# A change to a kernel

A Trainium2 kernel in Tile for eight cores. Each change is traced through the code before it is run; then its result is given, and at the end why.

## The inputs

From the reference program:

~~~python
kernel_name = 'mk_flamingo_gated_d1_seqx_r4_3bbf6c'
~~~

The reference program's inputs, by name, type and shape, before any split over the cores:

~~~text
x: bfloat16 [16, 256, 256]
ctx_1024: bfloat16 [16, 256, 256]
g_xattn: bfloat16 [1]
g_ffn: bfloat16 [1]
L0_xattn_Wq: bfloat16 [256, 256]
L0_xattn_bq: bfloat16 [256]
L0_xattn_Wk: bfloat16 [256, 256]
L0_xattn_bk: bfloat16 [256]
L0_xattn_Wv: bfloat16 [256, 256]
L0_xattn_bv: bfloat16 [256]
L0_xattn_Wo: bfloat16 [256, 256]
L0_xattn_bo: bfloat16 [256]
L0_ffn_w_router: bfloat16 [256, 8]
L0_ffn_w1: bfloat16 [8, 256, 512]
L0_ffn_w3: bfloat16 [8, 256, 512]
L0_ffn_w2: bfloat16 [8, 512, 256]
L0_ffn_ws1: bfloat16 [256, 512]
L0_ffn_ws3: bfloat16 [256, 512]
L0_ffn_ws2: bfloat16 [512, 256]
~~~

## The kernel

This version passes the check below.

~~~python
import math
from concourse import mybir
import concourse.bass as bass
dt = mybir.dt
AF = mybir.ActivationFunctionType
ALU = mybir.AluOpType
AX = mybir.AxisListType
BF, F32 = dt.bfloat16, dt.float32
CAP = 128.0
UNSAFE_SQ = (4.0 * 60.0) ** 2
NTANH = 2
WARM = {"w0": (6, 512)}
COLD = (0, 1, 2, 3, 4, 5, 6, 7, 8, 14)
ENG = {'H00': 'v', 'H01': 'a', 'H02': 'a', 'H03': 'a', 'H04': 'v', 'H05': 'a', 'H06': 'a', 'H07': 'a', 'H10': 'a', 'H11': 'a', 'H12': 'a', 'H13': 'v', 'H14': 'a', 'H15': 'v', 'H16': 'a', 'H17': 'a', 'Wk': 'a', 'Wq': 'a', 'Wv': 'v', 'ct0': 'a', 'ct1': 'a', 'ga00': 'aa', 'ga01': 'aa', 'ga10': 'aa', 'ga11': 'aa', 'gt00': 'a', 'gt01': 'a', 'gt10': 'a', 'gt11': 'a', 'kp00': 'a', 'kp01': 'a', 'kp10': 'a', 'kp11': 'v', 'pc0': 'v', 'pc1': 'v', 'pc2': 'v', 'pc3': 'v', 'qp00h0': 'a', 'qp00h1': 'a', 'qp01h0': 'v', 'qp01h1': 'v', 'qp1h0': 'v', 'qp1h1': 'a', 'xt00': 'v', 'xt01': 'v', 'xt1': 'v'}
ORDER = """
w0 ct0 Wk ct0 Wq xl00 xl00 Wk ct1 Wq bias xl01 xl00 bias xt00 kp00 ct1 xt00 xl01 gates qp00h0 kp00 xl11 qp00h0 kp01 kp10
Wv gates kp01 gates xl01 qp00h0 kp10 xl10 qp00h1 S0 kp11 qp00h1 Wv xr01 xl11 S1 xt01 qp00h1 vp0 xt01 qp01h1 S0 kp11 S2
vp0 qp01h1 S1 vp0 vp1 qp01h1 qp01h0 S3 xr00 S2 S3 PV0 PV1 qp01h0 vp1 xl10 PV2 S7 Wo PV3 xl11 qp01h0 xr10 S4 xl10 vp1 nm0
xt1 xr11 S7 S6 bounds pa0 PV7 xt1 Wo qp1h0 S4 pa0 S5 S6 qp1h0 PV4 pb0 qp1h0 qp1h1 bounds PV6 pb0 bounds S5 qp1h1 pb0 S9
PV5 S12 nm1 pa1 S9 PV9 qp1h1 S8 S12 pa1 pb1 pb0 S10 bounds S8 pb1 pc0 S11 pb1 S10 bounds S14 PV10 pc0 pb1 bounds PV8 pc0
S11 pc1 pc0 pc1 PV11 S13 S14 S13 nm2 pc1 pc1 S15 S15 pa2 rt0 PV12 pa2 rt0 sg01 sg01 rt0 PV15 gb00 gb00 gb00 gb00 sg01
gb01 gb01 PV14 ga00 rt0 ga00 ga00 PV13 sg00 sg00 nm3 gb01 gb01 pa3 G00 sg00 gt00 pb2 pa3 G00 G01 gt00 gt01 pb3 G00 ga01
rt0 G01 gt01 gs0 G01 pb2 gs0 G02 H00 pb3 pb2 ga01 H01 pb2 ga01 G03 G02 H00 pc2 G02 sh0 pc2 G03 pb3 pb3 H01 pc3 pc2 C00
G03 pc3 pc2 C01 pc3 pc3 rt1 bounds G05 rt1 G04 bounds fl1 rt1 G05 H02 gb10 G05 gb11 G04 H02 G04 sg11 G06 H05 sg11 G06
gb11 fl1 sg11 H05 H03 gb10 G07 G06 gb10 fl1 H03 G07 gb11 rt1 gb10 gb11 G07 H04 fl0 C02 ga10 sg10 H04 fl0 ga10 ga10 gt11
fl0 rt1 sg10 C03 C04 gt11 H06 C05 sg10 G11 H06 G11 ga11 ga11 G11 ga11 gs1 H07 G10 H07 gs1 G10 G12 G12 H11 gt10 G10 G13
C06 gt10 G12 C07 H10 G15 G13 G13 H11 H12 H10 G14 sh1 H13 FIN0 C10 G15 G14 G15 G14 H12 C11 H13 G16 H14 G16 G16 H14 G17
C12 C13 G17 G17 H15 C14 H15 H16 H16 H17 C15 H17 C16 C17
"""
def input_shard_spec():
    ax = ("core_a", "core_b", "hbm")
    return {"x": (ax, None, None), "ctx_1024": (ax, None, None)}
def kernel(tc, ins, outs):
    nc = tc.nc
    x, ctx, out = ins["x"], ins["ctx_1024"], outs[0]
    w = {k[3:]: v for k, v in ins.items() if k.startswith("L0_")}
    with (
        tc.sbuf_pool(name="cst", bufs=1) as C,
        tc.sbuf_pool(name="wk", bufs=3) as W,
        tc.sbuf_pool(name="wr", bufs=1) as WR,
        tc.psum_pool(name="ps2", bufs=2) as P2,
        tc.psum_pool(name="ps3", bufs=3) as P3,
        tc.psum_pool(name="ps1", bufs=1) as P1,
    ):
        ones = C.tile([128, 128], BF, name="ones")
        nc.vector.memset(ones[:], 1.0)
        zrow = C.tile([128, 512], BF, name="zrow")
        nc.vector.memset(zrow[:], 0.0)
        ident = C.tile([128, 128], BF, name="ident")
        nc.gpsimd.affine_select(out=ident[:], in_=ones[:], compare_op=ALU.is_equal, fill=0.0, base=0,
                                pattern=[[-1, 128]], channel_multiplier=1)
        mhalf = C.tile([128, 2], F32, name="mhalf")
        nc.vector.memset(mhalf[:], -0.5)
        wn = {nm: C.tile([128, 2, 256], BF, name=nm + "_n") for nm in ("Wk", "Wq", "Wv", "Wo")}
        x_sb = C.tile([128, 2, 2, 256], BF, name="x_sb")
        c_sb = C.tile([128, 2, 2, 256], BF, name="c_sb")
        def ldw(eng, nm):
            eng.dma_start(out=wn[nm][:], in_=w["xattn_" + nm][:, :].rearrange("(t p) d -> p t d", p=128))
        def ldc(eng, b):
            eng.dma_start(out=c_sb[:, b], in_=ctx[b].rearrange("(t p) d -> p t d", p=128))
        def ldx(eng, g):
            eng.dma_start(out=x_sb[:, g], in_=x[:, g * 128:(g + 1) * 128, :].rearrange("b p d -> p b d"))
        bqr = C.tile([1, 256], BF, name="bqr")
        bvb = C.tile([128, 256], BF, name="bvb")
        bob = C.tile([128, 256], BF, name="bob")
        gx = C.tile([128, 2], BF, name="gx")
        wr = C.tile([128, 2, 8], BF, name="wr")
        ldx(nc.sync, 0)
        ldc(nc.scalar, 0)
        ldw(nc.sync, "Wk")
        ldw(nc.scalar, "Wq")
        warm = C.tile([128, 2], F32, name="warm")
        nc.scalar.activation(warm[:], mhalf[:], AF.Exp)
        nc.sync.dma_start(out=bqr[:], in_=w["xattn_bq"][None, :])
        ldw(nc.sync, "Wv")
        nc.sync.dma_start(out=bvb[:], in_=w["xattn_bv"][None, :].to_broadcast([128, 256]))
        ldc(nc.sync, 1)
        ldx(nc.sync, 1)
        nc.sync.dma_start(out=gx[:, 0:1], in_=ins["g_xattn"][None, :].to_broadcast([128, 1]))
        nc.sync.dma_start(out=gx[:, 1:2], in_=ins["g_ffn"][None, :].to_broadcast([128, 1]))
        ldw(nc.sync, "Wo")
        nc.sync.dma_start(out=bob[:], in_=w["xattn_bo"][None, :].to_broadcast([128, 256]))
        nc.sync.dma_start(out=wr[:], in_=w["ffn_w_router"][:, :].rearrange("(k p) e -> p k e", p=128))
        w1 = C.tile([128, 9, 2, 512], BF, name="w1")
        w3 = C.tile([128, 9, 2, 512], BF, name="w3")
        w2 = C.tile([128, 9, 4, 256], BF, name="w2")
        ws1, ws3, ws2 = w1[:, 8], w3[:, 8], w2[:, 8]
        nc.sync.dma_start(out=ws1, in_=w["ffn_ws1"][:, :].rearrange("(k p) h -> p k h", p=128))
        nc.sync.dma_start(out=ws3, in_=w["ffn_ws3"][:, :].rearrange("(k p) h -> p k h", p=128))
        nc.sync.dma_start(out=ws2, in_=w["ffn_ws2"][:, :].rearrange("(k p) d -> p k d", p=128))
        for e in range(8):
            nc.sync.dma_start(out=w1[:, e], in_=w["ffn_w1"][e].rearrange("(k p) h -> p k h", p=128))
            nc.sync.dma_start(out=w3[:, e], in_=w["ffn_w3"][e].rearrange("(k p) h -> p k h", p=128))
            nc.sync.dma_start(out=w2[:, e], in_=w["ffn_w2"][e].rearrange("(k p) d -> p k d", p=128))
        pm = P1.tile([128, 512], F32, name="pm", tag="o")
        def warm_pe(n, cols=512):
            for _ in range(n):
                nc.tensor.matmul(pm[:, 0:cols], ones[:], zrow[:, 0:cols], start=True, stop=True)
        V = C.tile([128, 2, 2, 16, 17], BF, name="V")
        nc.gpsimd.memset(V[:, :, :, :, 16:17], 1.0)
        hb = C.tile([128, 8], BF, name="hb")
        with nc.allow_low_precision("sums of zeros and a single one"):
            nc.vector.tensor_reduce(hb[:], ident[:].rearrange("p (j d) -> p j d", d=16), axis=AX.X, op=ALU.add)
        mcol = C.tile([128, 2], F32, name="mcol")
        nc.vector.tensor_reduce(mcol[:], hb[:].rearrange("p (i r) -> p r i", r=2), axis=AX.X, op=ALU.add)
        ltri = C.tile([128, 128], BF, name="ltri")
        nc.gpsimd.affine_select(out=ltri[:], in_=ones[:], compare_op=ALU.is_gt, fill=0.0, base=0,
                                pattern=[[1, 128]], channel_multiplier=-1)
        iota1 = C.tile([128, 128], BF, name="iota1")
        nc.gpsimd.iota(iota1[:], pattern=[[1, 128]], base=1, channel_multiplier=0, allow_small_or_imprecise_dtypes=True)
        bcol = C.tile([128, 2], F32, name="bcol")
        tg = C.tile([128, 2], F32, name="tg")
        rare = []
        def wk():
            return WR if rare else W
        def pmt(shape, dtype, name):
            if not rare:
                return P3.tile(shape, dtype, name=name, tag="m")
            flat = rare[0][:, 0:math.prod(shape[1:])]
            if len(shape) == 2:
                return flat
            return flat.rearrange("p (a b) -> p a b", a=shape[1])
        def tr(dst, src):
            if rare:
                nc.tensor.matmul(dst, src, ident[:], start=True, stop=True)
            else:
                nc.tensor.transpose(dst, src, ident[:])
        def copy(eng, dst, src):
            if eng == "a":
                nc.scalar.copy(dst, src)
            else:
                nc.vector.tensor_copy(dst, src)
        tbo = C.tile([128, 256], F32, name="tbo")
        tg3 = C.tile([128, 3], F32, name="tg3")
        wT = {nm: C.tile([128, 2, 256], BF, name=nm + "_T") for nm in wn}
        wkT, wqT, wvT, woT = (wT[nm] for nm in ("Wk", "Wq", "Wv", "Wo"))
        def warm(n, cols):
            warm_pe(n, cols)
            yield
        def wtrans(nm, eng):
            pt = pmt([128, 2, 2, 128], BF, name="pt")
            for k in range(2):
                for r in range(2):
                    tr(pt[:, k, r, :], wn[nm][:, r, k * 128:(k + 1) * 128])
            yield
            src = pt[:].rearrange("p k r f -> p k (r f)")
            if nm == "Wo":
                nc.vector.tensor_scalar(woT[:], src, tg[:, 0:1], None, ALU.mult)
            else:
                copy(eng, wT[nm][:], src)
            yield
        def ctrans(b, eng):
            pt = pmt([128, 2, 2, 128], BF, name="pt")
            for t in range(2):
                for k in range(2):
                    tr(pt[:, k, t, :], c_sb[:, b, t, k * 128:(k + 1) * 128])
            yield
            copy(eng, cT[:, b], pt[:].rearrange("p k r f -> p k (r f)"))
            yield
        def bias():
            for h in range(2):
                nc.tensor.matmul(pm[:, h:h + 1], bqr[:, h * 128:(h + 1) * 128], ones[0:1, 0:1], start=True, stop=True)
            yield
            nc.vector.tensor_copy(bcol[:], pm[:, 0:2])
            yield
        def gates():
            nc.scalar.activation(tg[:], gx[:], AF.Tanh)
            yield
            for i, s in enumerate((1.0 / 3.0, 1.0 / 6.0, 2.0 / 3.0)):
                nc.gpsimd.tensor_scalar(tg3[:, i:i + 1], tg[:, 1:2], s, None, ALU.mult)
            yield
            nc.gpsimd.tensor_scalar(tbo[:], bob[:], tg[:, 0:1], None, ALU.mult)
            yield
        def resid(g, b):
            nc.gpsimd.tensor_tensor(xb[:, g, b, :], tbo[:], x_sb[:, g, b, :], ALU.add)
            yield
        def layernorm(src, dst):
            st = wk().tile([128, 6], F32, name="st", tag="st")
            mv = wk().tile([128, 2], F32, name="mv", tag="mv", bufs=4)
            nc.vector.bn_stats(st[:], src)
            nc.vector.bn_aggr(mv[:], st[:])
            ve = wk().tile([128, 1], F32, name="ve", tag="ve")
            nc.vector.tensor_scalar(ve[:], mv[:, 1:2], 1e-5, None, ALU.add)
            yield
            rs = wk().tile([128, 1], F32, name="rs", tag="rs", bufs=4)
            nc.gpsimd.tensor_tensor(rs[:], ve[:], mhalf[:, 0:1], ALU.pow)
            yield
            nc.vector.tensor_scalar(dst, src, mv[:, 0:1], rs[:], ALU.subtract, ALU.mult)
            yield
        def xln(g, b):
            yield from layernorm(x_sb[:, g, b], xn[:, g, b])
        kT = C.tile([128, 2, 2, 256], BF, name="kT")
        qr = C.tile([128, 2, 2, 256], BF, name="qr")
        qT = C.tile([128, 2, 2, 2, 2, 128], BF, name="qT")
        xn = C.tile([128, 2, 2, 256], BF, name="xn")
        cT = C.tile([128, 2, 2, 256], BF, name="cT")
        xnT = C.tile([128, 2, 2, 256], BF, name="xnT")
        def kproj(b, h, eng):
            pp = pmt([128, 256], F32, name="pp")
            for k in range(2):
                nc.tensor.matmul(pp[:], wkT[:, k, h * 128:(h + 1) * 128], cT[:, b, k, :], start=k == 0, stop=k == 1)
            yield
            copy(eng, kT[:, b, h], pp[:])
            yield
        def vproj(b):
            pp = pmt([128, 2, 256], F32, name="pp")
            for t in range(2):
                for k in range(2):
                    nc.tensor.matmul(pp[:, t, :], cT[:, b, k, t * 128:(t + 1) * 128], wvT[:, k, :], start=k == 0, stop=k == 1)
            yield
            for t in range(2):
                nc.vector.tensor_tensor(V[:, b, t, :, 0:16], pp[:, t].rearrange("p (h d) -> p h d", d=16),
                                        bvb[:].rearrange("p (h d) -> p h d", d=16), ALU.add)
                yield
        def xtrans(g, bs, eng):
            n = len(bs)
            pt = pmt([128, 2, n * 128], BF, name="pt")
            for i, b in enumerate(bs):
                for k in range(2):
                    tr(pt[:, k, i * 128:(i + 1) * 128], xn[:, g, b, k * 128:(k + 1) * 128])
            yield
            copy(eng, xnT[:, g, :, bs[0] * 128:(bs[0] + n) * 128], pt[:])
            yield
        def qproj(g, bs, h, eng):
            n = len(bs) * 128
            cols = slice(bs[0] * 128, bs[0] * 128 + n)
            pp = pmt([128, n], F32, name="pp")
            for k in range(2):
                nc.tensor.matmul(pp[:], wqT[:, k, h * 128:(h + 1) * 128], xnT[:, g, k, cols], start=k == 0, stop=k == 1)
            yield
            if eng == "a":
                nc.scalar.activation(qr[:, g, h, cols], pp[:], AF.Identity, bias=bcol[:, h:h + 1])
            else:
                nc.vector.tensor_scalar(qr[:, g, h, cols], pp[:], bcol[:, h:h + 1], None, ALU.add)
            yield
            for par in range(2):
                nc.vector.tensor_scalar(qT[:, g, par, h].rearrange("p b t -> p (b t)")[:, cols], qr[:, g, h, cols],
                                        mcol[:, par:par + 1], None, ALU.mult)
            yield
        x2 = C.tile([128, 2, 2, 256], F32, name="x2")
        xb = C.tile([128, 2, 2, 256], F32, name="xb")
        xn2 = C.tile([128, 2, 2, 256], BF, name="xn2")
        xn2T = C.tile([128, 2, 2, 256], BF, name="xn2T")
        pos, pTs = {}, {}
        def S(j, keep_warm):
            g, b, h, ip = j // 8, (j // 4) % 2, (j // 2) % 2, 2 * (j % 2)
            ps = P2.tile([128, 2, 2, 2, 128], F32, name="ps", tag="s")
            if keep_warm:
                nc.tensor.matmul(ps[:, 0].rearrange("p a b c -> p (a b c)"), ones[:], zrow[:], start=True, stop=True)
            for kc in range(2):
                for i in range(2):
                    r = 32 * (ip + i)
                    nc.tensor.matmul(ps[:, i, kc], kT[r:r + 32, b, h, kc * 128:(kc + 1) * 128],
                                     qT[r:r + 32, g, :, h, b, :], start=True, stop=True)
            yield
            pT = wk().tile([128, 2, 2, 2, 128], BF, name="pT", tag="pT", bufs=4)
            nc.scalar.activation(pT[:], ps[:], AF.Exp, scale=0.25)
            pTs[j] = pT
            yield
        def PV(j):
            b, h, ip = (j // 4) % 2, (j // 2) % 2, 2 * (j % 2)
            if j // 4 not in pos:
                pos[j // 4] = P1.tile([128, 16, 17], F32, name="po", tag="o")
            po, pT = pos[j // 4], pTs[j]
            for i in range(2):
                for par in range(2):
                    hd = h * 8 + 2 * (ip + i) + par
                    for kc in range(2):
                        nc.tensor.matmul(po[:, hd, :], pT[:, i, kc, par, :], V[:, b, kc, hd, :], start=kc == 0, stop=kc == 1)
            yield
        ons, oTs = {}, {}
        def norm(u):
            po = pos[u]
            rec = wk().tile([128, 16], F32, name="rec", tag="rec")
            nc.vector.reciprocal(rec[:], po[:, :, 16])
            on = wk().tile([128, 256], BF, name="on", tag="on")
            nc.vector.tensor_tensor(on[:].rearrange("p (h d) -> p h d", d=16), po[:, :, 0:16],
                                    rec[:].unsqueeze(2).to_broadcast([128, 16, 16]), ALU.mult)
            ons[u] = on
            yield
        def post1a(u):
            g, b = u // 2, u % 2
            on = ons[u]
            pt = pmt([128, 256], BF, name="pt")
            for k in range(2):
                tr(pt[:, k * 128:(k + 1) * 128], on[:, k * 128:(k + 1) * 128])
            yield
            oT = wk().tile([128, 256], BF, name="oT", tag="oT")
            nc.vector.tensor_copy(oT[:], pt[:])
            oTs[u] = oT
            yield
        def post1b(u):
            g, b = u // 2, u % 2
            oT = oTs[u]
            pw = pmt([128, 256], F32, name="pw")
            for k in range(2):
                nc.tensor.matmul(pw[:], oT[:, k * 128:(k + 1) * 128], woT[:, k, :], start=k == 0, stop=k == 1)
            yield
            nc.vector.tensor_tensor(x2[:, g, b, :], pw[:], xb[:, g, b, :], ALU.add)
            yield from layernorm(x2[:, g, b, :], xn2[:, g, b, :])
        lgs = [C.tile([128, 2, 8], F32, name=f"lg{g}") for g in range(2)]
        def post2(u, eng):
            g, b = u // 2, u % 2
            pt2 = pmt([128, 2, 128], BF, name="pt2")
            for k in range(2):
                tr(pt2[:, k, :], xn2[:, g, b, k * 128:(k + 1) * 128])
            yield
            copy(eng, xn2T[:, g, :, b * 128:(b + 1) * 128], pt2[:])
            yield
            pl = pmt([128, 8], F32, name="pl")
            for k in range(2):
                nc.tensor.matmul(pl[:], xn2T[:, g, k, b * 128:(b + 1) * 128], wr[:, k, :], start=k == 0, stop=k == 1)
            yield
            nc.vector.tensor_copy(lgs[g][:, b, :], pl[:])
            yield
        M = C.tile([128, 2, 2, 8], BF, name="M")
        cwb = C.tile([128, 2, 2, 8], BF, name="cwb")
        rks = [C.tile([128, 2, 8], F32, name=f"rk{g}") for g in range(2)]
        cw2 = C.tile([128, 2, 9], F32, name="cw2")
        onr = C.tile([128, 2, 256], BF, name="onr")
        csort = C.tile([128, 2, 8], F32, name="csort")
        ctop = C.tile([128, 8], F32, name="ctop")
        etab = C.tile([128, 9], F32, name="etab")
        turns = C.tile([1, 1], dt.int32, name="turns")
        code = C.tile([1, 2], dt.int32, name="code")
        codes = [None, None]
        frac = C.tile([128, 9], F32, name="frac")
        nc.gpsimd.iota(frac[:], pattern=[[1, 9]], base=0, channel_multiplier=0, allow_small_or_imprecise_dtypes=True)
        unsafe = C.tile([1, 1], F32, name="unsafe")
        def bounds():
            sqk = C.tile([128, 2, 2, 256], BF, name="sqk")
            sqq = C.tile([128, 2, 2, 256], BF, name="sqq")
            for b in range(2):
                nc.gpsimd.tensor_tensor(sqk[:, b], kT[:, b], kT[:, b], ALU.mult)
                yield
            for g in range(2):
                nc.gpsimd.tensor_tensor(sqq[:, g], qr[:, g], qr[:, g], ALU.mult)
                yield
            pb = pmt([128, 2, 8, 8], F32, name="pb")
            for i, sq in enumerate((sqk, sqq)):
                for j in range(8):
                    nc.tensor.matmul(pb[:, i, j, :], sq[:, j // 4, (j // 2) % 2, (j % 2) * 128:(j % 2 + 1) * 128], hb[:], start=True, stop=True)
            yield
            mk = wk().tile([128, 2], BF, name="mk", tag="mk")
            nc.vector.tensor_reduce(mk[:], pb[:].rearrange("p i j h -> p i (j h)"), axis=AX.X, op=ALU.max)
            yield
            pk = pmt([1, 2, 128], F32, name="pk")
            for i in range(2):
                nc.tensor.matmul(pk[:, i, :], mk[:, i:i + 1], ident[:], start=True, stop=True)
            yield
            kk = wk().tile([1, 2], F32, name="kk", tag="kk")
            nc.vector.tensor_reduce(kk[:], pk[:], axis=AX.X, op=ALU.max)
            nc.vector.tensor_scalar(unsafe[:], kk[:, 0:1], kk[:, 1:2], UNSAFE_SQ, ALU.mult, ALU.is_gt)
            nc.vector.tensor_scalar(unsafe[:], unsafe[:], 4.0, None, ALU.mult)
            yield
        def flags(g):
            pn = pmt([128, 8], F32, name="pn")
            for b in range(2):
                nc.tensor.matmul(pn[:], ones[:], M[:, g, b, :], start=b == 0, stop=b == 1)
            yield
            nc.vector.scalar_tensor_tensor(csort[:, g], frac[:, 0:8], 1.0 / 16.0, pn[:], ALU.mult, ALU.add)
            cf = wk().tile([1, 9], F32, name="cf", tag="cf")
            nc.vector.tensor_scalar(cf[:, 0:8], csort[0:1, g], CAP + 0.75, None, ALU.is_gt)
            nc.vector.tensor_copy(cf[:, 8:9], unsafe[:])
            cs = wk().tile([1, 1], F32, name="cs", tag="cs")
            nc.vector.tensor_reduce(cs[:], cf[:], axis=AX.X, op=ALU.add)
            nc.vector.tensor_copy(code[:, g:g + 1], cs[:])
            yield
            codes[g] = nc.values_load(code[0:1, g:g + 1], min_val=0, max_val=12)
            yield
        def run(gen):
            for _ in gen:
                pass
        def overflow(g):
            nc.vector.max(ctop[:], csort[:, g])
            sel = wk().tile([128, 8, 8], F32, name="sel", tag="sel")
            nc.vector.tensor_tensor(sel[:], csort[:, g].unsqueeze(1).to_broadcast([128, 8, 8]),
                                    ctop[:].unsqueeze(2).to_broadcast([128, 8, 8]), ALU.is_equal)
            nc.vector.tensor_tensor(sel[:], sel[:], frac[:, 0:8].unsqueeze(1).to_broadcast([128, 8, 8]), ALU.mult)
            nc.vector.tensor_reduce(etab[:, 0:8], sel[:], axis=AX.X, op=ALU.add)
            tmp = wk().tile([128, 2, 8], F32, name="tmp", tag="tmp")
            nc.vector.scalar_tensor_tensor(tmp[:], rks[g][:], CAP, cwb[:, g], ALU.is_gt, ALU.mult)
            nc.vector.tensor_scalar(cw2[:, :, 0:8], tmp[:], tg3[:, 2:3], None, ALU.mult)
            nc.vector.tensor_copy(turns[:], code[:, g:g + 1])
        def redo(g, big):
            kf = kT[:].rearrange("p b h t -> p (b h t)")
            vf, of = V[:].rearrange("p b k h d -> p (b k h d)"), onr[:].rearrange("p b d -> p (b d)")
            qf, hbf = qr[:, g].rearrange("p h t -> p (h t)"), wk().tile([128, 8], F32, name="hbf", tag="ex")
            nc.vector.tensor_copy(hbf[:], hb[:])
            with tc.For_i(0, 2) as b:
                ps, pt = rare[0][:, 0:256], rare[0][:, 256:512].rearrange("p (k f) -> p k f", k=2)
                with tc.For_i(0, 2) as h:
                    po = big[:, 0, 0:17]
                    kh = wk().tile([128, 256], BF, name="kh", tag="kh", bufs=1)
                    qh = wk().tile([128, 128], BF, name="qh", tag="qh", bufs=1)
                    vh = wk().tile([128, 2, 136], BF, name="vh", tag="vh", bufs=1)
                    oh = wk().tile([128, 128], F32, name="oh", tag="oh", bufs=1)
                    nc.vector.tensor_copy(kh[:], kf[:, bass.ds(h * 256 + b * 512, 256)])
                    nc.vector.tensor_copy(qh[:], qf[:, bass.ds(h * 256 + b * 128, 128)])
                    for k in range(2):
                        nc.vector.tensor_copy(vh[:, k], vf[:, bass.ds(h * 136 + b * 544 + k * 272, 136)])
                    with tc.For_i(0, 8) as j:
                        q1 = wk().tile([128, 128], BF, name="q1", tag="q1", bufs=1)
                        nc.vector.tensor_scalar(q1[:], qh[:], hbf[:, bass.ds(j, 1)], None, ALU.mult)
                        nc.tensor.matmul(ps, q1[:], kh[:], start=True, stop=True)
                        mx = wk().tile([128, 1], F32, name="mx", tag="mx")
                        nc.vector.tensor_reduce(mx[:], ps, axis=AX.X, op=ALU.max)
                        nc.vector.tensor_scalar(mx[:], mx[:], -0.25, None, ALU.mult)
                        pe = wk().tile([128, 256], BF, name="pe", tag="on")
                        nc.scalar.activation(pe[:], ps, AF.Exp, bias=mx[:], scale=0.25)
                        for k in range(2):
                            tr(pt[:, k], pe[:, k * 128:(k + 1) * 128])
                        pT = wk().tile([128, 2, 128], BF, name="pTr", tag="oT")
                        nc.vector.tensor_copy(pT[:], pt)
                        v1 = wk().tile([128, 2, 17], BF, name="v1", tag="v1", bufs=1)
                        nc.vector.tensor_copy(v1[:], vh[:, :, bass.ds(j * 17, 17)])
                        for k in range(2):
                            nc.tensor.matmul(po, pT[:, k], v1[:, k], start=k == 0, stop=k == 1)
                        rec = wk().tile([128, 1], F32, name="rec", tag="rec")
                        nc.vector.reciprocal(rec[:], po[:, 16:17])
                        nc.vector.tensor_scalar(oh[:, bass.ds(j * 16, 16)], po[:, 0:16], rec[:], None, ALU.mult)
                    nc.vector.tensor_copy(of[:, bass.ds(h * 128 + b * 256, 128)], oh[:])
            for b in range(2):
                u = 2 * g + b
                ons[u] = onr[:, b]
                run(post1a(u))
                run(post1b(u))
                run(post2(u, "v"))
            run(route(g))
            nc.vector.tensor_scalar(cw2[:, :, 0:8], cwb[:, g], tg3[:, 2:3], None, ALU.mult)
            nc.vector.tensor_copy(cw2[:, :, 8:9], tg3[:, 0:1].unsqueeze(1).to_broadcast([128, 2, 1]))
            nc.vector.tensor_copy(etab[:], frac[:])
            nc.vector.memset(turns[:], 9)
            nc.vector.memset(accs[g][:], 0.0)
        def dense(g, i, big):
            w1f, w3f = (wt[:].rearrange("p e k h -> p (e k h)") for wt in (w1, w3))
            w2f, cwf = w2[:].rearrange("p e c d -> p (e c d)"), cw2[:].rearrange("p t e -> p (t e)")
            py2 = rare[0][:].rearrange("p (t f) -> p t f", t=2)
            eint = wk().tile([1, 1], dt.int32, name="eint", tag="eint")
            nc.vector.tensor_copy(eint[:], etab[0:1, bass.ds(i, 1)])
            e = nc.tensor.value_load(eint[0:1, 0:1], min_val=0, max_val=8)
            ev = nc.vector.value_load(eint[0:1, 0:1], min_val=0, max_val=8)
            hs = wk().tile([128, 4, 256], BF, name="hs", tag="hs")
            for cp in range(2):
                p = big[:].rearrange("p w (c f) -> p w c f", c=2)
                for wi, wf in enumerate((w1f, w3f)):
                    for ci in range(2):
                        c = cp * 2 + ci
                        for k in range(2):
                            nc.tensor.matmul(p[:, wi, ci, :], wf[:, bass.ds(e * 1024 + (k * 512 + c * 128), 128)], xn2T[:, g, k, :],
                                             start=k == 0, stop=k == 1)
                run(act_mul(hs[:, cp * 2:cp * 2 + 2, :], p[:, 0], p[:, 1], [128, 2, 256], False, None))
            for t in range(2):
                py = py2[:, t]
                for c in range(4):
                    nc.tensor.matmul(py, hs[:, c, t * 128:(t + 1) * 128], w2f[:, bass.ds(e * 1024 + c * 256, 256)], start=c == 0, stop=c == 3)
                nc.vector.scalar_tensor_tensor(x2[:, g, t, :], py, cwf[:, bass.ds(ev + t * 9, 1)], x2[:, g, t, :], ALU.mult, ALU.add)
        def route(g):
            lg, rk = lgs[g], rks[g]
            m8 = wk().tile([128, 2, 8], F32, name="m8", tag="m8")
            for b in range(2):
                nc.vector.max(m8[:, b, :], lg[:, b, :])
            nc.vector.tensor_tensor(M[:, g], lg[:], m8[:, :, 1:2].to_broadcast([128, 2, 8]), ALU.is_ge)
            df = wk().tile([128, 2, 8], F32, name="df", tag="df")
            nc.vector.tensor_tensor(df[:], lg[:], m8[:, :, 0:1].to_broadcast([128, 2, 8]), ALU.subtract)
            yield
            pr = pmt([128, 2, 8], F32, name="pr")
            nc.tensor.matmul(pr[:, 0, :], ltri[:], M[:, g, 0, :], start=True, stop=True)
            nc.tensor.matmul(pr[:, 1, :], ltri[:], M[:, g, 1, :], start=True, stop=False)
            nc.tensor.matmul(pr[:, 1, :], ones[:], M[:, g, 0, :], start=False, stop=True)
            yield
            nc.vector.scalar_tensor_tensor(rk[:], pr[:], 1.0, M[:, g], ALU.add, ALU.mult)
            yield
            ex = wk().tile([128, 2, 8], F32, name="ex", tag="ex")
            nc.scalar.activation(ex[:], df[:], AF.Exp)
            yield
            sm = wk().tile([128, 2], F32, name="sm", tag="sm")
            nc.vector.tensor_reduce(sm[:], ex[:], axis=AX.X, op=ALU.add)
            rc = wk().tile([128, 2], F32, name="rc", tag="rc")
            nc.vector.reciprocal(rc[:], sm[:])
            nc.vector.tensor_tensor(ex[:], ex[:], M[:, g], ALU.mult)
            nc.vector.tensor_tensor(cwb[:, g], ex[:], rc[:].unsqueeze(2).to_broadcast([128, 2, 8]), ALU.mult)
            yield
        def act_mul(h_out, p1, p3, shape, tanh_form, scal):
            sl = wk().tile(shape, BF, name="sl", tag="sl")
            if tanh_form:
                nc.scalar.activation(sl[:], p1, AF.Tanh, scale=0.5)
                yield
                u = wk().tile(shape, BF, name="u", tag="u")
                nc.vector.scalar_tensor_tensor(u[:], sl[:], 1.0, p1, ALU.add, ALU.mult)
                sl = u
            else:
                nc.scalar.activation(sl[:], p1, AF.Silu)
                yield
            if scal is None:
                nc.vector.tensor_tensor(h_out, p3, sl[:], ALU.mult)
            else:
                nc.vector.scalar_tensor_tensor(h_out, p3, scal, sl[:], ALU.mult, ALU.mult)
            yield
        accs, hss = {}, {}
        def SG1(g, cp, tanh_form):
            if g not in hss:
                hss[g] = wk().tile([128, 4, 256], BF, name="hs", tag="hs")
            hs = hss[g]
            p = P2.tile([128, 2, 2, 256], F32, name="p", tag="s")
            for wi, wt in enumerate((ws1, ws3)):
                for ci in range(2):
                    c = cp * 2 + ci
                    for k in range(2):
                        nc.tensor.matmul(p[:, wi, ci, :], wt[:, k, c * 128:(c + 1) * 128], xn2T[:, g, k, :],
                                         start=k == 0, stop=k == 1)
            yield
            yield from act_mul(hs[:, cp * 2:cp * 2 + 2, :], p[:, 0], p[:, 1], [128, 2, 256], tanh_form, tg3[:, 1:2] if tanh_form else tg3[:, 0:1])
        def SG2(g, acc=None):
            if acc is None:
                acc = (P1 if g else P3).tile([128, 2, 256], F32, name="acc", tag="mo"[g])
                accs[g] = acc
            hs = hss[g]
            for t in range(2):
                for c in range(4):
                    nc.tensor.matmul(acc[:, t, :], hs[:, c, t * 128:(t + 1) * 128], ws2[:, c, :], start=t + c == 0, stop=False,
                                     skip_group_check=True)
            yield
        Gs = [C.tile([128, 2, 8, 128], BF, name=f"G{g}") for g in range(2)]
        GTs = [C.tile([128, 8, 2, 128], BF, name=f"GT{g}") for g in range(2)]
        xgs = [C.tile([128, 2, 2, 512], BF, name=f"xg{g}") for g in range(2)]
        csls = [C.tile([128, 8], F32, name=f"csl{g}") for g in range(2)]
        def Gbuild(g, hf):
            for e in range(4 * hf, 4 * hf + 4):
                for t in range(2):
                    nc.vector.tensor_scalar(Gs[g][:, t, e, :], iota1[:], rks[g][:, t, e:e + 1], None, ALU.is_equal)
                yield
        def gather(g, hf, eng):
            px = P2.tile([128, 2, 512], F32, name="px", tag="s")
            for k in range(2):
                for t in range(2):
                    nc.tensor.matmul(px[:, k, :], xn2[:, g, t, k * 128:(k + 1) * 128],
                                     Gs[g][:, t, 4 * hf:4 * hf + 4, :].rearrange("p e r -> p (e r)"), start=t == 0, stop=t == 1)
            yield
            for k in range(2):
                copy(eng[k], xgs[g][:, hf, k], px[:, k])
                yield
        def gslot(g, ntanh):
            pc = pmt([128, 8], F32, name="pc")
            for e in range(8):
                for t in range(2):
                    nc.tensor.matmul(pc[:, e:e + 1], Gs[g][:, t, e, :], cwb[:, g, t, e:e + 1], start=t == 0, stop=t == 1)
            yield
            if ntanh:
                nc.vector.tensor_scalar(csls[g][:, 0:ntanh], pc[:, 0:ntanh], tg3[:, 0:1], None, ALU.mult)
            nc.vector.tensor_scalar(csls[g][:, ntanh:8], pc[:, ntanh:8], tg3[:, 2:3], None, ALU.mult)
            yield
        def gtrans(g, hf, eng):
            pg = pmt([128, 4, 2, 128], BF, name="pg")
            for e in range(4):
                for t in range(2):
                    tr(pg[:, e, t, :], Gs[g][:, t, 4 * hf + e, :])
            yield
            copy(eng, GTs[g][:, 4 * hf:4 * hf + 4], pg[:])
            yield
        hts, yss = {}, {}
        def G1(g, e, tanh_form):
            p = P2.tile([128, 2, 4, 128], F32, name="p", tag="s")
            for wi, wt in enumerate((w1[:, e], w3[:, e])):
                for c in range(4):
                    for k in range(2):
                        nc.tensor.matmul(p[:, wi, c, :], wt[:, k, c * 128:(c + 1) * 128],
                                         xgs[g][:, e // 4, k, (e % 4) * 128:(e % 4 + 1) * 128], start=k == 0, stop=k == 1)
            yield
            h = wk().tile([128, 4, 128], BF, name="h", tag="h")
            hts[g, e] = h
            yield from act_mul(h[:], p[:, 0], p[:, 1], [128, 4, 128], tanh_form, None)
        def G2(g, e, eng):
            h = hts[g, e]
            py = pmt([128, 256], F32, name="py")
            for c in range(4):
                nc.tensor.matmul(py[:], h[:, c, :], w2[:, e, c, :], start=c == 0, stop=c == 3)
            yield
            ys = wk().tile([128, 256], BF, name="ys", tag="ys")
            if eng == "a":
                nc.scalar.mul(ys[:], py[:], csls[g][:, e:e + 1])
            else:
                nc.vector.tensor_scalar(ys[:], py[:], csls[g][:, e:e + 1], None, ALU.mult)
            yss[g, e] = ys
            yield
        def SC(g, e):
            for t in range(2):
                nc.tensor.matmul(accs[g][:, t, :], GTs[g][:, e, t, :], yss[g, e][:], start=False, stop=e == 7 and t == 1, skip_group_check=True)
            yield
        mine = C.tile([128, 2, 2, 256], BF, name="mine")
        every = [[C.tile([128, 8, 256], BF, name=f"every{g}{b}") for b in range(2)] for g in range(2)]
        def finish(g):
            def total():
                for b in range(2):
                    nc.vector.tensor_tensor(mine[:, g, b], accs[g][:, b], x2[:, g, b], ALU.add)
            total()
            with tc.If(codes[g] > 0):
                rare.append(P3.tile([128, 512], F32, name="rare", tag="m"))
                big = P2.tile([128, 2, 512], F32, name="big", tag="s")
                with tc.If(codes[g] > 3) as c:
                    redo(g, big)
                with c.Else():
                    overflow(g)
                n = nc.values_load(turns[0:1, 0:1], min_val=1, max_val=9)
                with tc.For_i(0, n) as i:
                    dense(g, i, big)
                total()
            rare.clear()
            ev = every[g]
            with tc.collective(replica_groups=[list(range(8))], shared_outs=[ev[0][:], ev[1][:]], sems=2) as cc:
                for b in range(2):
                    cc.remote_dma_broadcast_einops(ev[b][:], mine[:, g, b], remote_sem=cc.sems[b], repeat="R p f -> S p R f")
                for b in range(2):
                    cc.wait_inc(cc.sems[b], 16, acquire=[ev[b][:]])
            for b in range(2):
                nc.sync.dma_start(out=out[:, g * 128:(g + 1) * 128, :].rearrange("(r b) p d -> b p r d", b=2)[b], in_=ev[b][:])
        NT = NTANH
        steps = {}
        def add(name, gen, *args):
            steps[name] = gen(*args)
        E = ENG
        for n, (k, c) in WARM.items():
            add(n, warm, k, c)
        for nm in wn:
            add(nm, wtrans, nm, E.get(nm, "v"))
        add("bias", bias)
        add("gates", gates)
        add("bounds", bounds)
        for b in range(2):
            add(f"ct{b}", ctrans, b, E.get(f"ct{b}", "v"))
            add(f"vp{b}", vproj, b)
            for h in range(2):
                add(f"kp{b}{h}", kproj, b, h, E.get(f"kp{b}{h}", "v"))
        for g in range(2):
            for b in range(2):
                add(f"xr{g}{b}", resid, g, b)
                add(f"xl{g}{b}", xln, g, b)
        for nm, g, bs in (("00", 0, (0,)), ("01", 0, (1,)), ("1", 1, (0, 1))):
            add("xt" + nm, xtrans, g, bs, E.get("xt" + nm, "v"))
            for h in range(2):
                add(f"qp{nm}h{h}", qproj, g, bs, h, E.get(f"qp{nm}h{h}", "v"))
        for j in range(16):
            add(f"S{j}", S, j, j not in COLD)
            add(f"PV{j}", PV, j)
        for u in range(4):
            add(f"nm{u}", norm, u)
            add(f"pa{u}", post1a, u)
            add(f"pb{u}", post1b, u)
            add(f"pc{u}", post2, u, E.get(f"pc{u}", "v"))
        for g in range(2):
            nt = NT if g == 0 else 0
            add(f"rt{g}", route, g)
            add(f"fl{g}", flags, g)
            for hf in range(2):
                add(f"sg{g}{hf}", SG1, g, hf, g == 0)
                add(f"gb{g}{hf}", Gbuild, g, hf)
                add(f"ga{g}{hf}", gather, g, hf, E.get(f"ga{g}{hf}", "av"))
                add(f"gt{g}{hf}", gtrans, g, hf, E.get(f"gt{g}{hf}", "v"))
            add(f"sh{g}", SG2, g)
            add(f"gs{g}", gslot, g, nt)
            for e in range(8):
                add(f"G{g}{e}", G1, g, e, e < nt)
                add(f"H{g}{e}", G2, g, e, E.get(f"H{g}{e}", "a"))
                add(f"C{g}{e}", SC, g, e)
        first, last = ORDER.split("FIN0")
        for g, part in enumerate((first, last)):
            with tc.manual_schedule():
                for name in part.split():
                    next(steps[name])
            finish(g)
~~~

## The check

Each version is built for the chip and then run in the instruction-level simulator with its race detector on. The run must end, and the outputs must be finite and agree with the reference within bounds. A version can fail by a data race, a semaphore race, a deadlock, NaN or inf, wrong values, a read of memory that it has not written, or a refusal by the build. The simulator fills memory that was never written with NaN and refuses most reads of bytes that still belong to an earlier tile. Tile gives a tile its slot at its first write; tiles of one tag take their slots in the order in which the code first writes them, while other ready work may be reordered; a deadlock over slots is found when the kernel is built.

## Change 1, to the kernel above

~~~diff
--- before.py
+++ after.py
@@ -1,6 +1,7 @@
 import math
 from concourse import mybir
 import concourse.bass as bass
+from concourse.replica_groups import get_cc_xor_peer_info
 dt = mybir.dt
 AF = mybir.ActivationFunctionType
 ALU = mybir.AluOpType
@@ -353,7 +354,10 @@
             nc.vector.tensor_scalar(unsafe[:], kk[:, 0:1], kk[:, 1:2], UNSAFE_SQ, ALU.mult, ALU.is_gt)
             nc.vector.tensor_scalar(unsafe[:], unsafe[:], 4.0, None, ALU.mult)
             yield
+        every = [[C.tile([128, 8, 256], BF, name=f"every{g}{b}") for b in range(2)] for g in range(2)]
         def flags(g):
+            for half in every[g]:
+                nc.gpsimd.memset(half[:], 0.0)
             pn = pmt([128, 8], F32, name="pn")
             for b in range(2):
                 nc.tensor.matmul(pn[:], ones[:], M[:, g, b, :], start=b == 0, stop=b == 1)
@@ -588,7 +592,6 @@
                 nc.tensor.matmul(accs[g][:, t, :], GTs[g][:, e, t, :], yss[g, e][:], start=False, stop=e == 7 and t == 1, skip_group_check=True)
             yield
         mine = C.tile([128, 2, 2, 256], BF, name="mine")
-        every = [[C.tile([128, 8, 256], BF, name=f"every{g}{b}") for b in range(2)] for g in range(2)]
         def finish(g):
             def total():
                 for b in range(2):
@@ -606,12 +609,18 @@
                     dense(g, i, big)
                 total()
             rare.clear()
-            ev = every[g]
-            with tc.collective(replica_groups=[list(range(8))], shared_outs=[ev[0][:], ev[1][:]], sems=2) as cc:
+        def send(g, cc):
+            ev, sems = every[g], cc.sems[2 * g:2 * g + 2]
+            for arm in tc.SwitchCoreId([mybir.EngineType.Pool], n=128):
+                r = arm.logical % 8
+                to = get_cc_xor_peer_info(arm.logical, r)
                 for b in range(2):
-                    cc.remote_dma_broadcast_einops(ev[b][:], mine[:, g, b], remote_sem=cc.sems[b], repeat="R p f -> S p R f")
-                for b in range(2):
-                    cc.wait_inc(cc.sems[b], 16, acquire=[ev[b][:]])
+                    cc.remote_dma(ev[b][:, r, :], mine[:, g, b], remote_sem=sems[b], pid=to.peer_pid,
+                                  routing_id=to.peer_routing_id, dma_engine_mask=to.peer_dma_mask)
+                if r == 0:
+                    inc = sum(get_cc_xor_peer_info(arm.logical + q, q).peer_dma_mask.bit_count() for q in range(8))
+                    for b in range(2):
+                        cc.wait_inc(sems[b], inc, acquire=[ev[b][:]])
             for b in range(2):
                 nc.sync.dma_start(out=out[:, g * 128:(g + 1) * 128, :].rearrange("(r b) p d -> b p r d", b=2)[b], in_=ev[b][:])
         NT = NTANH
@@ -663,8 +672,13 @@
                 add(f"H{g}{e}", G2, g, e, E.get(f"H{g}{e}", "a"))
                 add(f"C{g}{e}", SC, g, e)
         first, last = ORDER.split("FIN0")
-        for g, part in enumerate((first, last)):
+        def part(g, names):
             with tc.manual_schedule():
-                for name in part.split():
+                for name in names.split():
                     next(steps[name])
             finish(g)
+        part(0, first)
+        with tc.collective(replica_groups=[list(range(8))], shared_outs=[h[:] for pair in every for h in pair], sems=4) as cc:
+            send(0, cc)
+            part(1, last)
+            send(1, cc)
~~~

### Trace

1. Hunks in order.
 (a) Imports `get_cc_xor_peer_info`.
 (b) Moves `every` (four tiles [128, 8, 256] BF, pool `C`) above `flags`; `flags(g)` gains two `nc.gpsimd.memset(half[:], 0.0)`.
 (c) Deletes the old `every` line.
 (d) Cuts the collective out of `finish(g)`; new `send(g, cc)` takes sems 2g and 2g+1, switches on core id on Pool, issues two `cc.remote_dma` per arm, and waits only in arms with `r == 0`; the output DMA stays for every arm.
 (e) Replaces two collectives of two sems with one of four, opened after part 0 and holding `send(0)`, part 1 and `send(1)`.

2. Space and names. `every` keeps its shape, 8·256·2 = 4096 bytes per partition, four tiles, same pool, so the total is unchanged. `every` is now bound before `flags` and `send` are called. `mine` is still bound before `finish` runs. `part` is a new function name; the old loop variable `part` is gone. The generators `fl0` and `fl1` look up `every[g]` when first advanced, by which time the list exists. Names resolve.

3. Operands of the memset. GpSimd writes SBUF bf16, which is legal; PSUM is not touched. Its neighbours on Pool at that point are `bounds` multiplies and `resid`. Those touch `sqk`, `sqq` and `xb`, not `every`, so the known lack of a barrier between Q7 cores has nothing to bite on. Each memset covers 2048 elements per partition.

4. Can a remote write land on core 0 before its memset, and be erased? `fl0` and `fl1` each occur three times in ORDER. The first `fl1` follows `G04 bounds`, the first `fl0` follows `H04`, and `FIN0` comes after `H13`. All six lie in `first`. So both pairs of memsets are traced before `with tc.collective(... shared_outs=[h[:] for pair in every for h in pair] ...)`. The four tiles are listed as shared outputs, so the readiness that peers wait for is tied to tiles whose last local access is the memset. For g = 1 the memset is also in part 0, not inside the open collective. How the readiness signal is emitted is not among the printed lines, but the placement gives it the right dependency.

5. Where does each core send? `to = get_cc_xor_peer_info(arm.logical, r)` with `r = arm.logical % 8`.
 Core 0: r = 0, 0 xor 0 = 0, itself, row 0.
 Core 1: r = 1, 1 xor 1 = 0, row 1.
 Core 5: 5 xor 5 = 0, row 5.
 Core 7: 7 xor 7 = 0, row 7.
 Read as an xor peer, every transfer goes to core 0 of the group. Shapes agree: `ev[b][:, r, :]` is [128, 256] and `mine[:, g, b]` is [128, 256]. The eight rows are disjoint, so no two senders write the same bytes. The earlier form, `remote_dma_broadcast_einops` with `R p f -> S p R f`, delivered every row to every core; the new form delivers rows to one core only.

6. Does the wait on core 0 have the right count? `inc` sums the mask bits of `get_cc_xor_peer_info(arm.logical + q, q)` for q = 0..7. In an `r == 0` arm `arm.logical` is a multiple of 8, so logical + q is sender q, and the peer distance q is the one that sender uses. The wait therefore counts exactly the engines named by the eight masks. If each mask has two engines the sum is 16, the constant of the old wait. The mask width is in an unseen helper, but it is taken from the same helper on both sides. The Trainium skill, on its DMA page, says that only the full increment means all data landed; the wait asks for the full sum.

7. Can increments of different rounds meet one wait? `cc.sems[2 * g:2 * g + 2]` gives 0,1 for g = 0 and 2,3 for g = 1. The slices are disjoint and each sem belongs to one b, so a fast core's second send cannot fill the first wait. Cores 1 to 7 receive no increments and have no wait, so nothing hangs there. How `wait_inc` accounts for the other `r == 0` arms (8, 16, ...) is not printed; arm 0 is the first.

8. Could Pool on core 0, blocked in `send(0)`, starve part 1? After `FIN0` the names are C, G, H steps, using PE, ACT and DVE. None issues a Pool operation. Other cores reach `send(0)` without needing core 0's part 1. No wait cycle shows. The `tc.If` of `finish(1)` now stands within the collective; whether the builder accepts that is not visible.

9. `mine[:, g, b]` has separate halves per g, and `total()` for g = 1 writes only half 1, so sends of g = 0 still in flight are not overwritten. Inside `finish` both writes to a half precede its send.

10. What does each core write to its output? The line `nc.sync.dma_start(out=out[:, g * 128:(g + 1) * 128, :]..., in_=ev[b][:])` is outside the `for arm` loop, so all eight cores run it.
 Core 0: after the wait, rows 0..7 hold the eight cores' `mine`; the output is right.
 Core 1: no peer sends to it, its own row went to core 0, and its only writer of `every[0][0]` is the memset. It stores zeros in all rows.
 Cores 2 to 7: the same, in both g and both b.
 The bytes are written, so this is neither an unwritten read nor NaN. They are finite zeros in a full-size output where x plus attention and FFN terms belongs.

11. Does a printed line make the other cores' outputs irrelevant? `input_shard_spec` covers only `x` and `ctx_1024`; no output shard is named. The passing version gave the full result to every core, as a replicated output needs. The check says that outputs must agree with the reference and does not name core 0. Whether it reads one core's copy is the undecided point; step 10 is harmful if it reads all.

12. Weighing. Ordering, semaphore counts and space close. The certain effect is that seven of eight cores store zeros where they formerly stored the whole result, on every schedule. The lesser risks are builder limits on control flow inside the collective and accounting across switch arms. The careful zeroing suggests that only core 0's copy may be wanted, which leaves a real chance of a pass, but the printed lines favour a mismatch. The forecast is finite wrong values on cores 1 to 7.

Verdict before the run: it gives wrong values (chance of passing: 45 in 100).

### Result

The version passed the check.

## Why change 1 passed

A near version read memory that it had not written, or went out of bounds:

~~~text
concourse.bass_interp.WorkerFailure: Worker process crashed during simulation: 5 (exit code 1), 8 (exit code 1)
Worker 5 raised RuntimeError: Attempt to read data for sbuf tensor every00_231 (id: 72) accessed memory that's uninitialized
(The other workers' errors are in this exception's `raised`, and on stderr.)
~~~

From that version to this one (the hunks that bear on the fault; one other is left out):

~~~diff
--- before.py
+++ after.py
@@ -355,5 +355,8 @@
             nc.vector.tensor_scalar(unsafe[:], unsafe[:], 4.0, None, ALU.mult)
             yield
+        every = [[C.tile([128, 8, 256], BF, name=f"every{g}{b}") for b in range(2)] for g in range(2)]
         def flags(g):
+            for half in every[g]:
+                nc.gpsimd.memset(half[:], 0.0)
             pn = pmt([128, 8], F32, name="pn")
             for b in range(2):
@@ -608,16 +610,16 @@
                 total()
             rare.clear()
-            ev = every[g]
-            with tc.collective(replica_groups=[list(range(8))], shared_outs=[ev[0][:], ev[1][:]], sems=2) as cc:
-                for arm in tc.SwitchCoreId([mybir.EngineType.Pool], n=128):
-                    r = arm.logical % 8
-                    to = get_cc_xor_peer_info(arm.logical, r)
+        def send(g, cc):
+            ev, sems = every[g], cc.sems[2 * g:2 * g + 2]
+            for arm in tc.SwitchCoreId([mybir.EngineType.Pool], n=128):
+                r = arm.logical % 8
+                to = get_cc_xor_peer_info(arm.logical, r)
+                for b in range(2):
+                    cc.remote_dma(ev[b][:, r, :], mine[:, g, b], remote_sem=sems[b], pid=to.peer_pid,
+                                  routing_id=to.peer_routing_id, dma_engine_mask=to.peer_dma_mask)
+                if r == 0:
+                    inc = sum(get_cc_xor_peer_info(arm.logical + q, q).peer_dma_mask.bit_count() for q in range(8))
                     for b in range(2):
-                        cc.remote_dma(ev[b][:, r, :], mine[:, g, b], remote_sem=cc.sems[b], pid=to.peer_pid,
-                                      routing_id=to.peer_routing_id, dma_engine_mask=to.peer_dma_mask)
-                    if r == 0:
-                        total_inc = sum(get_cc_xor_peer_info(arm.logical + q, q).peer_dma_mask.bit_count() for q in range(8))
-                        for b in range(2):
-                            cc.wait_inc(cc.sems[b], total_inc, acquire=[ev[b][:]])
+                        cc.wait_inc(sems[b], inc, acquire=[ev[b][:]])
             for b in range(2):
                 nc.sync.dma_start(out=out[:, g * 128:(g + 1) * 128, :].rearrange("(r b) p d -> b p r d", b=2)[b], in_=ev[b][:])
@@ -671,7 +673,12 @@
                 add(f"C{g}{e}", SC, g, e)
         first, last = ORDER.split("FIN0")
-        for g, part in enumerate((first, last)):
+        def part(g, names):
             with tc.manual_schedule():
-                for name in part.split():
+                for name in names.split():
                     next(steps[name])
             finish(g)
+        part(0, first)
+        with tc.collective(replica_groups=[list(range(8))], shared_outs=[h[:] for pair in every for h in pair], sems=4) as cc:
+            send(0, cc)
+            part(1, last)
+            send(1, cc)
~~~

The place most exposed is the pair of stores in `send`, outside the arms, which read all of `ev[b]` on every core. Every sender names core 0, so on the other seven no peer writes `every`.

In the near version nothing else wrote it: worker 5 stopped on `every00_231`, "uninitialized", likely at the g = 0, b = 0 store. Worker 8's error is not printed. `nc.gpsimd.memset(half[:], 0.0)` now writes those bytes.

That memset could itself have erased arrived rows on core 0. All six `fl0` and `fl1` entries precede `FIN0`, and the collective opens later with the four tiles in `shared_outs`.

`cc.wait_inc` only declares a count. The stores follow the join, so they wait for the largest count over the arms, and the join pads the arms that announce none. Core 0 therefore stores after all eight rows land, with sems 0,1 and 2,3 kept apart per g.

Cores 1 to 7 store finite zeros, yet the run passed. The likely rule, from the result and not from a printed line, is that those copies are not held against the full reference.

On a chip. No chip run of this version is shown, and a pass in the simulator leaves that open.

The trace in hindsight. Step 10's facts hold: cores 1 to 7 store zeros. Step 12 turned them into wrong values by assuming that the check compares those copies. Step 11 left this open, though it had first leaned on "as a replicated output needs", which no printed line states. The printed code did offer a hint, whose second half step 12 noted but outweighed: `if r == 0` collects on one core only, and the memsets serve no purpose except to make the other stores readable.

Two steps misread the wait. Step 8's "Pool on core 0, blocked in `send(0)`" does not hold for the arrival count, since `wait_inc` executes nothing there by default; no wait cycle arises, as it concluded. Step 7's "have no wait" for cores 1 to 7 misses the join, which pads their arms so that the stores after it are covered.

Step 3 omits Pool work in `gates` and the `pow` in `layernorm`; neither touches `every`. Steps 4 and 6 recount correctly.

To carry over. When an all-to-all broadcast becomes a gather to one core, check that the other cores' remaining reads have a local writer ordered before remote data arrives, and settle which cores' outputs are compared before calling their contents wrong.
